# A change to a kernel

A Trainium2 kernel in raw Bass. Each change is traced through the code before it is run; then its result is given, and at the end why.

## The inputs

From the reference program:

~~~python
kernel_name = 'mk_lm_tower_d1_tok_ids2048_r4_0bc050'
~~~

The reference program's inputs, by name, type and shape:

~~~text
x: int32 [4, 512]
L0_tok_Wq: float32 [4, 512, 128]
L0_tok_Wk: float32 [4, 512, 128]
L0_attn_wq: float32 [512, 512]
L0_attn_wk: float32 [64, 512]
L0_attn_wv: float32 [64, 512]
L0_attn_wo: float32 [512, 512]
L0_attn_bq: float32 [512]
L0_attn_bk: float32 [64]
L0_attn_bv: float32 [64]
L0_ffn_ln1_w: float32 [512]
L0_ffn_ln2_w: float32 [512]
L0_ffn_wq: float32 [512, 2048]
L0_ffn_wk: float32 [512, 512]
L0_ffn_wv: float32 [512, 512]
L0_ffn_wo: float32 [2048, 512]
L0_ffn_qnorm_w: float32 [2048]
L0_ffn_knorm_w: float32 [512]
L0_ffn_router_w: float32 [512, 8]
L0_ffn_router_bias: float32 [8]
L0_ffn_wg: float32 [8, 512, 256]
L0_ffn_wu: float32 [8, 512, 256]
L0_ffn_wd: float32 [8, 256, 512]
~~~

## The kernel

This version passes the check below. Parts that the changes do not touch are left out, as marked.

~~~python
from contextlib import ExitStack
import concourse.bass as bass
import numpy as np
from concourse import mybir
F32 = mybir.dt.float32
F32R = mybir.dt.float32r
I32 = mybir.dt.int32
ALU = mybir.AluOpType
ACT = mybir.ActivationFunctionType
AX_X = mybir.AxisListType.X
P = 128
BATCH, SEQ, D = 4, 512, 512
# ... lines 13 to 20 left out
    def sb(self, name, shape, dt=F32):
        return self.ctx.enter_context(self.nc.sbuf_tensor(f"{self.stage}_{name}", shape, dt))
# ... lines 23 to 31 left out
def token_stage(nc, H, const, tok_w, ids_dram, pe_dram, iota_dram):
# ... lines 33 to 38 left out
    with ExitStack() as ctx:
# ... lines 40 to 68 left out
        w_in, w_hi, w_lo, w_now = m.sem("w_in"), m.sem("w_hi"), m.sem("w_lo"), m.sem("w_now")
# ... lines 70 to 74 left out
        waited = m.sem("waited")
# ... lines 76 to 84 left out
        def _(sp):
# ... lines 86 to 88 left out
            sp.dma_start(W[:], tok_w.rearrange("l (t p) n -> p l t n", p=P)).then_inc(w_in, 16)
        @block.gpsimd
        def _(pool):
            pool.wait_ge(w_in, 16)
            pool.tensor_copy(W_h[:].bitcast(F32R), W[:]).then_inc(w_hi, 1)
            pool.wait_ge(w_hi, 1)
            pool.tensor_tensor(W_l[:], W[:], W_h[:], ALU.subtract).then_inc(w_lo, 1)
            for t in range(TILES):
                pool.wait_ge(enc_hi, t + 1)
                pool.tensor_tensor(E_l[:, t], H[:, t], E_h[:, t].bitcast(F32), ALU.subtract).then_inc(enc_lo, 1)
            pool.wait_ge(w_lo, 1)
            with pool.Fori(0, TOK_LAYERS) as l:
# ... lines 101 to 103 left out
                for u in range(U):
# ... lines 105 to 107 left out
                    pool.tensor_tensor(E_l[:, t], H[:, t], E_h[:, t].bitcast(F32), ALU.subtract).then_inc(enc_lo, 1)
        @block.tensor
        def _(pe):
            pe.wait_ge(const_ready, 32)
            def transposes(l, b):
                pe.wait_ge(enc, l * U + QT * (b + 1))
                for t in range(DT):
                    x = b * (DT + 2) + t
                    pe.wait_ge(x_lo, l * X + older(x))
                    for j in range(QT):
                        mm = pe.transpose(X_bank[x % 2][:, bass.ts(j, P)], H[:, b * QT + j, bass.ts(t, P)], ident[:])
                    mm.then_inc(x_done, 1)
            def projections(l, b):
                if b == 0:
                    pe.wait_ge(w_now, l * 2 + 2)
                for r in range(2):
                    x = b * (DT + 2) + DT + r
                    pe.wait_ge(x_lo, l * X + b * (DT + 2) + DT)
                    for t in range(DT):
                        c = bass.ts(r, TOK_DQK)
# ... lines 128 to 130 left out
            def score(l, u):
# ... lines 132 to 135 left out
                product(pe, S_bank[u % 2][:, 0:n], (QK_h[b % 2][:, 0, bass.ts(q, P)], QK_l[b % 2][:, 0, bass.ts(q, P)]),
                        (QK_h[b % 2][:, 1, 0:n], QK_l[b % 2][:, 1, 0:n]), True, True).then_inc(s_done, 1)
            def turn(l, u):
# ... lines 139 to 141 left out
                for k in range(q + 1):
                    mm = pe.transpose(T_bank[u % 2][:, bass.ts(k, P)], Pr[u % 2][:, bass.ts(k, P)], ident[:])
                mm.then_inc(pt_done, 1)
            def apply(l, u):
# ... lines 146 to 149 left out
                for k in range(q + 1):
                    mm = product(pe, O_bank[u % 2][:], (PT_h[u % 2][:, bass.ts(k, P)], PT_l[u % 2][:, bass.ts(k, P)]),
# ... lines 152 to 168 left out
        def _(act):
            for t in range(TILES):
                act.wait_ge(enc, t + 1)
                act.copy(E_h[:, t], H[:, t]).then_inc(enc_hi, 1)
            def take(l, x):
# ... lines 174 to 176 left out
                act.copy(to, X_bank[x % 2][:]).then_inc(x_hi, 1)
# ... lines 178 to 184 left out
            def turned(l, u):
# ... lines 186 to 189 left out
                act.copy(PT_h[u % 2][:, 0:n], T_bank[u % 2][:, 0:n]).then_inc(pt_hi, 1)
            def encoded(l, u):
                b, q = unit(u)
                act.wait_ge(enc, l * U + TILES + u + 1)
                act.copy(E_h[:, b * QT + q], H[:, b * QT + q]).then_inc(enc_hi, 1)
# ... lines 195 to 211 left out
        def _(dve):
# ... lines 213 to 220 left out
            def take(l, x):
# ... lines 222 to 225 left out
                dve.tensor_tensor(lo, X_bank[x % 2][:], h.bitcast(F32), ALU.subtract).then_inc(x_lo, 1)
# ... lines 227 to 235 left out
            def turned(l, u):
# ... lines 237 to 241 left out
                dve.tensor_tensor(PT_l[u % 2][:, 0:n], T_bank[u % 2][:, 0:n], PT_h[u % 2][:, 0:n].bitcast(F32),
                                  ALU.subtract).then_inc(pt_lo, 1)
# ... lines 244 to 265 left out
def attn_project(nc, H, const, Q_jobs, K_jobs, V_jobs, w_dram, b_dram, cos_dram, sin_dram):
    HQ, HKV, DH = 16, 2, 32
    ROT = (HQ + HKV) * DH
    N = ROT + HKV * DH
    NQ = HQ * DH
    EPS = 1e-5
    ident, _, const_ready = const
    with ExitStack() as ctx:
# ... lines 274 to 294 left out
        w_in, tabs_in, w_hi, w_lo = m.sem("w_in"), m.sem("tabs_in"), m.sem("w_hi"), m.sem("w_lo")
# ... lines 296 to 298 left out
        waited = m.sem("waited")
# ... lines 300 to 303 left out
        def _(sp):
            sp.dma_start(W[:], w_dram.rearrange("(t p) n -> p t n", p=P)).then_inc(w_in, 16)
# ... lines 306 to 309 left out
        def _(pool):
            pool.wait_ge(w_in, 16)
            pool.wait_ge(w_hi, 1)
            pool.tensor_tensor(W_l[:], W[:], W_h[:].bitcast(F32), ALU.subtract).then_inc(w_lo, 1)
            pool.wait_ge(tabs_in, 48)
            def turn(b, j):
# ... lines 316 to 319 left out
                for half in range(2):
                    sn = sin[:, j, bass.ts(half, DH // 2)].unsqueeze(1).to_broadcast([P, HQ + HKV, DH // 2])
# ... lines 322 to 326 left out
        def _(pe):
            pe.wait_ge(const_ready, 32)
            def transposes(b, j):
                pe.wait_ge(ln, b * (4 * QT) + 4 * j + 4)
                pe.wait_ge(xt_lo, b * QT + older(j))
                for t in range(DT):
                    mm = pe.transpose(X_bank[j % 2][:, bass.ts(t, P)], XN[j % 2][:, bass.ts(t, P)], ident[:])
                mm.then_inc(xt_done, 1)
            def products(b, j):
                pe.wait_ge(xt_lo, b * QT + j + 1)
                pe.wait_ge(biased, b * (3 * QT) + 3 * older(j))
                for bank, lo, hi, done in ((Q_bank, 0, NQ, q_done), (KV_bank, NQ, N, kv_done)):
                    for t in range(DT):
                        mm = product(pe, bank[j % 2][:, 0:hi - lo], (XT_h[j % 2][:, bass.ts(t, P)], XT_l[j % 2][:, bass.ts(t, P)]),
                                     (W_h[:, t, lo:hi], W_l[:, t, lo:hi]), t == 0, t == DT - 1)
                    mm.then_inc(done, 1)
            pe.wait_ge(w_lo, 1)
# ... lines 344 to 350 left out
        def _(act):
            act.wait_ge(w_in, 16)
            act.copy(W_h[:], W[:]).then_inc(w_hi, 1)
            act.wait_ge(eps_ok, 1)
            with act.Fori(0, BATCH) as b:
                for j in range(QT):
# ... lines 357 to 360 left out
                    act.copy(XT_h[j % 2][:], X_bank[j % 2][:]).then_inc(xt_hi, 1)
        @block.vector
        def _(dve):
            dve.memset(eps[:], EPS).then_inc(eps_ok, 1)
            dve.wait_ge(tabs_in, 48)
            def normalise(b, j):
# ... lines 367 to 377 left out
                dve.tensor_scalar(XN[j % 2][:], H[:, t].rearrange("p o d -> p (o d)"), mv[:, 0:1], rstd[:, 0:1],
                                  ALU.subtract, ALU.mult).then_inc(ln, 1)
            def lower(b, j):
                dve.wait_ge(xt_hi, b * QT + j + 1)
                dve.tensor_tensor(XT_l[j % 2][:], X_bank[j % 2][:], XT_h[j % 2][:].bitcast(F32), ALU.subtract).then_inc(xt_lo, 1)
            def rotate(b, j):
                jobs = bass.ds(b * HKV, HKV)
                by_job = lambda x: x.rearrange("p (g c) -> p g c", g=HKV)
                cs = cos[:, j].unsqueeze(1).to_broadcast([P, HQ + HKV, DH])
# ... lines 387 to 400 left out
            with dve.Fori(0, BATCH) as b:
                for s in range(QT + 1):
                    if s < QT:
                        normalise(b, s)
                        lower(b, s)
                    if s >= 1:
                        rotate(b, s - 1)
def attn_attend(nc, H, const, Q_jobs, K_jobs, V_jobs, wo_dram):
    HQ, HKV, DH = 16, 2, 32
    R = HQ // HKV
    SIDE = P // DH
    HALVES = R // SIDE
    SCALE = DH ** -0.5
    JOBS = BATCH * HKV
    U = R * QT
# ... lines 416 to 420 left out
    EVENTS = [(QT * h - 3, "q", h % R) for h in range(1, R + 1)] + [(U - 2, "k", 0)]
# ... lines 422 to 425 left out
    with ExitStack() as ctx:
        m = Stage(nc, ctx, "at")
        Wo = m.sb("Wo", [P, HQ // SIDE, D])
        Wo_h = m.sb("Wo_h", [P, HQ // SIDE, D], F32R)
        Wo_l = m.sb("Wo_l", [P, HQ // SIDE, D], F32R)
        q_in = [m.sb(f"q_in{i}", [P, QT, P]) for i in range(2)]
# ... lines 432 to 445 left out
        w_in, w_hi, w_lo = m.sem("w_in"), m.sem("w_hi"), m.sem("w_lo")
        q_ready, k_ready, v_ready = m.sem("q_ready"), m.sem("k_ready"), m.sem("v_ready")
        op_done, op_hi, op_lo = m.sem("op_done"), m.sem("op_hi"), m.sem("op_lo")
# ... lines 449 to 451 left out
        waited = m.sem("waited")
# ... lines 453 to 459 left out
        def _(sp):
            sp.dma_start(Wo[:], wo_dram.rearrange("(g p) n -> p g n", p=P)).then_inc(w_in, 16)
        @block.gpsimd
        def _(pool):
            def bring_queries(job, h):
                src = Q_jobs[:, bass.ds(job, 1), :, bass.ts(h, DH)].rearrange("p o j c -> p (o j) c")
                pool.tensor_copy(q_in[h % 2][:].rearrange("p j (r c) -> p j r c", r=SIDE),
                                 src.unsqueeze(2).to_broadcast([P, QT, SIDE, DH])).then_inc(q_ready, 1)
            def bring_keys(job):
                src = K_jobs[:, bass.ds(job, 1)].rearrange("p o j c -> p (o j) c")
                pool.tensor_copy(k_in[:].rearrange("p j (r c) -> p j r c", r=SIDE),
                                 src.unsqueeze(2).to_broadcast([P, QT, SIDE, DH])).then_inc(k_ready, 1)
            def slot(i, s):
                for e, far, what, h in events(s):
                    before = BEFORE if what == "k" else R if h == 0 else h if h >= 3 else h - 1
                    pool.wait_ge(op_done, positive((i + far) * NE + before))
                    job = i + far + (h == 0)
                    if not isinstance(job, int):
                        job = job % JOBS
                    if what == "q":
                        bring_queries(job, h)
                    else:
                        bring_keys(job)
            bring_keys(0)
            bring_queries(0, 0)
            pool.wait_ge(w_in, 16)
            pool.wait_ge(w_hi, 1)
            pool.tensor_tensor(Wo_l[:], Wo[:], Wo_h[:].bitcast(F32), ALU.subtract).then_inc(w_lo, 1)
            for s in range(-LEAD, 0):
                slot(0, s)
            with pool.Fori(0, JOBS) as i:
                pool.wait_ge(pv_done, i * HALVES)
                pool.tensor_copy(V[:].unsqueeze(1), V_jobs[:, bass.ds(i, 1)]).then_inc(v_ready, 1)
                for s in range(U):
                    slot(i, s)
        @block.tensor
        def _(pe):
            pe.wait_ge(const_ready, 32)
            def transposed(src):
                for j in range(QT):
                    mm = pe.transpose(X_bank[:, bass.ts(j, P)], src[:, j], ident[:])
                mm.then_inc(op_done, 1)
            def operand(i, e, what, h):
                if what == "k":
                    pe.wait_ge(k_ready, i + 2)
                else:
                    pe.wait_ge(q_ready, i * R + (h or R) + 1)
                pe.wait_ge(op_lo, i * NE + BEFORE + e)
                transposed(k_in if what == "k" else q_in[h % 2])
            def score(i, w):
                h, q = w // QT % R, QT - 1 - w % QT
                n = width(w)
                pe.wait_ge(op_lo, (i + w // U) * NE + BEFORE + h)
                pe.wait_ge(s_masked, positive(i * U + w - 1))
                pe.matmul(S_bank[w % 2][:, 0:n], Q_s[h % 2][:, bass.ts(q, P)], K_s[:, 0:n], start=True, stop=True)\
                  .then_inc(s_done, 1)
            def turn(i, w):
                pe.wait_ge(p_norm, i * U + w + 1)
                pe.wait_ge(pt_ok, positive(i * U + w - 1))
                for k in range(width(w) // P):
                    mm = pe.transpose(T_bank[w % 2][:, bass.ts(k, P)], Pr[w % 4][:, bass.ts(k, P)], ident[:])
# ... lines 521 to 531 left out
            def out(i, g, f, j):
                pe.wait_ge(o_lo, i * HALVES + f + 1)
                pe.wait_ge(added, i * HALVES * QT + max(f * QT + j - 1, 0))
                w = bass.ds(g * HALVES + f, 1)
                product(pe, Y_bank[j % 2][:], (O_h[:, bass.ts(j, P)], O_l[:, bass.ts(j, P)]),
                        (Wo_h[:, w].rearrange("p o n -> p (o n)"), Wo_l[:, w].rearrange("p o n -> p (o n)")),
                        True, True).then_inc(wo_done, 1)
            def slot(i, g, s):
                score(i, s + LEAD)
                if s + TURN >= 0:
                    turn(i, s + TURN)
                for e, far, what, h in events(s):
                    operand(i + far, e, what, h)
                if s >= 0:
                    f, at = divmod(s, SIDE * QT)
                    for k in KEY_TILES.get(at, ()):
                        apply(i, f, k)
                    if at in OUT_TILES:
                        out(i, g, f, OUT_TILES[at])
            pe.wait_ge(k_ready, 1)
            transposed(k_in)
            pe.wait_ge(q_ready, 1)
            pe.wait_ge(op_lo, 1)
            transposed(q_in[0])
            for s in range(-LEAD, 0):
                slot(0, 0, s)
            pe.wait_ge(w_lo, 1)
            with pe.Fori(0, BATCH) as b:
                with pe.Fori(0, HKV) as g:
                    for s in range(U):
                        slot(b * HKV + g, g, s)
        def stacked(what, h):
            return Q_s[h % 2] if what == "q" else K_s
        @block.scalar
        def _(act):
            def upper(n, what, h):
                act.wait_ge(op_done, n)
                act.copy(stacked(what, h)[:], X_bank[:]).then_inc(op_hi, 1)
            def exps(i, w):
                n = width(w)
                act.wait_ge(s_masked, i * U + w + 1)
                act.wait_ge(rden_ok, positive(i * U + w - 3))
                act.activation(Pr[w % 4][:, 0:n], Pr[w % 4][:, 0:n], ACT.Exp, bias=least[:, w % 4:w % 4 + 1],
                               scale=-1.0, accum_out=den[:, w % 4:w % 4 + 1]).then_inc(p_done, 1)
            def turned(i, w):
                r, q = w // QT % R, QT - 1 - w % QT
                act.wait_ge(pt_done, i * U + w + 1)
                act.wait_ge(pv_done, i * HALVES + max(w // (SIDE * QT) - 1, 0))
                act.copy(PT[r // SIDE][:, r % SIDE, 0:q + 1, bass.ts(q, P)], T_bank[w % 2][:, 0:P * (q + 1)].rearrange("p (k n) -> p k n", n=P))\
                   .then_inc(pt_ok, 1)
            def slot(i, s):
                if s + TURN >= 0:
                    turned(i, s + TURN)
                for e, far, what, h in events(s):
                    if what == "k":
                        act.wait_ge(s_done, (i + far) * U + U)
                    upper((i + far) * NE + BEFORE + e + 1, what, h)
                if s >= 0 and s % (SIDE * QT) == O_HI:
                    f = s // (SIDE * QT)
                    act.wait_ge(pv_done, i * HALVES + f + 1)
                    act.wait_ge(wo_done, (i * HALVES + f) * QT)
                    act.copy(O_h[:], O_bank[:]).then_inc(o_hi, 1)
                exps(i, s + LEAD)
            upper(1, "k", 0)
            upper(2, "q", 0)
            act.wait_ge(w_in, 16)
            act.copy(Wo_h[:], Wo[:]).then_inc(w_hi, 1)
            for s in range(-LEAD, 0):
                slot(0, s)
            with act.Fori(0, JOBS) as i:
                for s in range(U):
                    slot(i, s)
        @block.vector
        def _(dve):
            dve.wait_ge(const_ready, 32)
            def lower(n, what, h):
                dve.wait_ge(op_hi, n)
                x = stacked(what, h)
                parts = (slice(2 * DH, 4 * DH),) if what == "q" else (slice(DH, 2 * DH), slice(3 * DH, 4 * DH))
                for rows in parts:
                    last = dve.tensor_tensor(x[rows], X_bank[rows], x[rows].bitcast(F32), ALU.subtract)
                last.then_inc(op_lo, 1)
# ... lines 614 to 625 left out
                dve.reciprocal(rden[:, one], den[:, one]).then_inc(rden_ok, 1)
                dve.wait_ge(rden_ok, i * U + w + 1)
                dve.tensor_scalar(Pr[w % 4][:, 0:n], Pr[w % 4][:, 0:n], rden[:, one], None, ALU.mult).then_inc(p_norm, 1)
            def slot(i, b, s):
                mask_scores(i, s + LEAD)
                for e, far, what, h in events(s):
                    lower((i + far) * NE + BEFORE + e + 1, what, h)
                if s >= 0 and s % (SIDE * QT) == O_LO:
                    dve.wait_ge(o_hi, i * HALVES + s // (SIDE * QT) + 1)
                    dve.tensor_tensor(O_l[:], O_bank[:], O_h[:].bitcast(F32), ALU.subtract).then_inc(o_lo, 1)
                if s + LEAD - 1 >= 0:
                    normalise(i, s + LEAD - 1)
                if s > 0 and s % (SIDE * QT) - 1 in OUT_TILES:
                    j = OUT_TILES[s % (SIDE * QT) - 1]
                    x = H[:, bass.ds(b * QT + j, 1)].rearrange("p o d -> p (o d)")
                    dve.wait_ge(wo_done, (i * HALVES + s // (SIDE * QT)) * QT + j + 1)
                    dve.tensor_tensor(x, Y_bank[j % 2][:], x, ALU.add).then_inc(added, 1)
            lower(1, "k", 0)
            lower(2, "q", 0)
            for s in range(-LEAD, 0):
                slot(0, 0, s)
            with dve.Fori(0, BATCH) as b:
                with dve.Fori(0, HKV) as g:
                    for s in range(U):
                        slot(b * HKV + g, b, s)
def block_project(nc, H, const, h_dram, q_dram, k_dram, v_dram, w_dram, ln1_dram, norm_dram, cos_dram, sin_dram):
    HQ, HKV, DH, RD = 16, 4, 128, 64
    NQ, NK = HQ * DH, HKV * DH
    N = NQ + 2 * NK
    ROT = NQ + NK
    CH = N // D
    LN_EPS, RMS_EPS = 1e-5, 1e-6
    ORDER = (4, 0, 1, 2, 3, 5)
    ident, _, const_ready = const
    with ExitStack() as ctx:
        m = Stage(nc, ctx, "bp")
# ... lines 662 to 672 left out
        rc = m.sb("rc", [P, HQ + HKV, RD])
        rs = m.sb("rs", [P, HQ + HKV, RD])
# ... lines 675 to 682 left out
        w_in = [m.sem(f"w_in{i}") for i in range(2)]
        w_hi, w_lo, tabs_in, saved = m.sem("w_hi"), m.sem("w_lo"), m.sem("tabs_in"), m.sem("saved")
# ... lines 685 to 690 left out
        waited = m.sem("waited")
# ... lines 692 to 696 left out
        q_view = q_dram.rearrange("(b g) (j p) n -> b j p g n", b=BATCH, p=P)
# ... lines 698 to 700 left out
        def _(sp):
            for i, c in enumerate(ORDER):
                if i >= 2:
                    sp.wait_ge(w_lo, i - 1)
                sp.dma_start(W[i % 2], w_dram[:, bass.ts(c, D)].rearrange("(t p) n -> p t n", p=P)).then_inc(w_in[i % 2], 16)
# ... lines 706 to 711 left out
            with sp.Fori(0, BATCH) as b:
                for j in range(QT):
# ... lines 714 to 716 left out
                    for view, lo, hi in ((q_view, 0, NQ), (k_view, NQ, ROT), (v_view, ROT, N)):
                        sp.dma_start(view[bass.ds(b, 1), j].rearrange("o p g n -> p (o g) n"),
                                     r[:, lo:hi].rearrange("p (g n) -> p g n", g=HKV)).then_inc(stored[j % 2], 16)
# ... lines 720 to 722 left out
        def _(pool):
            for i, c in enumerate(ORDER):
                w = bass.ts(c, D)
                pool.wait_ge(w_hi, i + 1)
                pool.tensor_tensor(W_l[:, :, w], W[i % 2], W_h[:, :, w].bitcast(F32), ALU.subtract).then_inc(w_lo, 1)
            pool.wait_ge(tabs_in, 64)
            with pool.Fori(0, BATCH) as b:
                for j in range(QT):
# ... lines 731 to 734 left out
                    for half in range(2):
                        sn = sin[:, j, bass.ts(half, RD // 2)].unsqueeze(1).to_broadcast([P, HQ + HKV, RD // 2])
                        pool.tensor_tensor(o[:, :, half], x[:, :, 1 - half], sn, ALU.mult).then_inc(turned, 1)
        @block.tensor
        def _(pe):
            pe.wait_ge(const_ready, 32)
            def transposes(b, j):
                pe.wait_ge(ln, b * (7 * QT) + 7 * j + 7)
                pe.wait_ge(xt_lo, b * QT + (j - 1 if j else 0))
                for t in range(DT):
                    mm = pe.transpose(X_bank[j % 2][:, bass.ts(t, P)], XN[:, bass.ts(t, P)], ident[:])
                mm.then_inc(xt_done, 1)
            def products(b, j, again):
                pe.wait_ge(xt_lo, b * QT + j + 1)
                for i, c in enumerate(ORDER):
                    if not again:
                        pe.wait_ge(w_lo, i + 1)
# ... lines 752 to 755 left out
                    for t in range(DT):
                        mm = product(pe, C_bank[c][:], (XT_h[j % 2][:, bass.ts(t, P)], XT_l[j % 2][:, bass.ts(t, P)]),
                                     (W_h[:, t, bass.ts(c, D)], W_l[:, t, bass.ts(c, D)]), t == 0, t == DT - 1)
# ... lines 759 to 770 left out
        def _(act):
            def halve(i):
                act.wait_ge(w_in[i % 2], 16 * (i // 2 + 1))
                act.copy(W_h[:, :, bass.ts(ORDER[i], D)], W[i % 2]).then_inc(w_hi, 1)
            act.wait_ge(eps_ok, 2)
            def norms(b, j):
# ... lines 777 to 786 left out
                act.copy(XT_h[j % 2][:], X_bank[j % 2][:]).then_inc(xt_hi, 1)
            def squares(b, j):
                for i, c in enumerate(ORDER):
                    act.wait_ge(c_done, b * (CH * QT) + CH * j + i + 1)
                    if c == 5:
# ... lines 792 to 795 left out
                        act.copy(raw[j % 2][:, ROT:N], C_bank[c][:]).then_inc(v_out, 1)
# ... lines 797 to 824 left out
        def _(dve):
# ... lines 826 to 829 left out
            def norms(b, j):
# ... lines 831 to 840 left out
                dve.tensor_scalar(x, x, mv[:, 0:1], rstd[:, 0:1], ALU.subtract, ALU.mult).then_inc(ln, 1)
# ... lines 842 to 849 left out
                dve.tensor_tensor(XT_l[j % 2][:], X_bank[j % 2][:], XT_h[j % 2][:].bitcast(F32), ALU.subtract).then_inc(xt_lo, 1)
            def leave(b, j):
                r = raw[j % 2]
                dve.wait_ge(stored[j % 2], b * (16 * 3 * QT // 2) + 16 * 3 * (j // 2))
                for i, c in enumerate(ORDER[:5]):
                    w = norm[:, bass.ts(c, D)]
                    dve.wait_ge(squared, b * (5 * QT) + 5 * j + i + 1)
                    if c == 4:
# ... lines 858 to 860 left out
                        dve.scalar_tensor_tensor(out=r[:, bass.ts(c, D)], in0=C_bank[c][:], scalar=rstd[:, 3:4], in1=w,
                                                 op0=ALU.mult, op1=ALU.mult).then_inc(left, 1)
                    else:
                        dve.tensor_tensor(r[:, bass.ts(c, D)], C_bank[c][:], w, ALU.mult).then_inc(left, 1)
                dve.wait_ge(q_std, b * QT + j)
                dve.reduce_sum(ssqs[:], ssq[:], AX_X).then_inc(q_inv, 1)
                cs = cos[:, j].unsqueeze(1).to_broadcast([P, HQ + HKV, RD])
# ... lines 868 to 881 left out
            for j in range(QT):
                if j + 1 < QT:
                    norms(BATCH - 1, j + 1)
                leave(BATCH - 1, j)
def block_attend(nc, X1, const, q_dram, k_dram, v_dram, wo_dram):
    HQ, HKV, DH = 16, 4, 128
    R = HQ // HKV
    SCALE = float(DH) ** -0.5
    JOBS = BATCH * HKV
    U = R * QT
    ident, mask, const_ready = const
    LEAD, TURN = 13, 10
    APPLY = 5
    KEY_TILES = {3: (0,), 0: (1,), 1: (2, 3)}
# ... lines 896 to 901 stand in the diff
    PRIOR = (0, 1, 3, 4, 2)
    def positive(n):
# ... lines 904 to 910 stand in the diff
        k_in = m.sb("k_in", [P, QT, P])
        v_in = m.sb("v_in", [P, QT, P])
        Q_h = [m.sb(f"Q_h{i}", [P, SEQ], F32R) for i in range(2)]
        Q_l = [m.sb(f"Q_l{i}", [P, SEQ], F32R) for i in range(2)]
        K_h, K_l = m.sb("K_h", [P, SEQ], F32R), m.sb("K_l", [P, SEQ], F32R)
        V_h, V_l = m.sb("V_h", [P, QT, P], F32R), m.sb("V_l", [P, QT, P], F32R)
        Pr = [m.sb(f"Pr{i}", [P, SEQ]) for i in range(4)]
        PT_h = [m.sb(f"PT_h{i}", [P, QT, SEQ], F32R) for i in range(2)]
        PT_l = [m.sb(f"PT_l{i}", [P, QT, SEQ], F32R) for i in range(2)]
        O_h = m.sb("O_h", [P, R, SEQ], F32R)
        O_l = m.sb("O_l", [P, R, SEQ], F32R)
        least, den, rden = m.sb("least", [P, 4]), m.sb("den", [P, 4]), m.sb("rden", [P, 4])
        S_bank = [m.bank(f"S_bank{i}") for i in range(2)]
        T_bank = [m.bank(f"T_bank{i}") for i in range(2)]
# ... lines 925 to 927 left out
        w_in = [m.sem(f"w_in{i}") for i in range(2)]
        w_hi, w_lo = m.sem("w_hi"), m.sem("w_lo")
        q_loaded = [m.sem(f"q_loaded{i}") for i in range(2)]
        k_loaded, v_loaded = m.sem("k_loaded"), m.sem("v_loaded")
        v_hi, v_lo, half_applied = m.sem("v_hi"), m.sem("v_lo"), m.sem("half_applied")
        op_done, op_hi, op_lo = m.sem("op_done"), m.sem("op_hi"), m.sem("op_lo")
        s_done, s_masked, p_done, rden_ok, p_norm = m.sem("s_done"), m.sem("s_masked"), m.sem("p_done"), m.sem("rden_ok"), m.sem("p_norm")
        pt_done, pt_hi, pt_lo, pv_done = m.sem("pt_done"), m.sem("pt_hi"), m.sem("pt_lo"), m.sem("pv_done")
        o_hi, o_lo, wo_done, added = m.sem("o_hi"), m.sem("o_lo"), m.sem("wo_done"), m.sem("added")
        waited = m.sem("waited")
        block = ctx.enter_context(nc.Block())
        def width(w):
            return P * (QT - w % QT)
        def events(s):
            far, unit = divmod(s + LEAD, U)
# ... lines 943 to 957 stand in the diff
                job = i if h else i + 1
                sp.dma_start(q_in[h % 2][:], blocked(q_dram, job % JOBS, h * P, P)).then_inc(q_loaded[h % 2], 16)
            with sp.Fori(0, JOBS) as i:
                query_load(i, 0)
                query_load(i, 1)
                sp.wait_ge(op_done, i * NE + PRIOR[4])
                sp.dma_start(k_in[:], blocked(k_dram, (i + 1) % JOBS, 0, P)).then_inc(k_loaded, 16)
                sp.wait_ge(v_lo, (i + 1) * 2)
                sp.dma_start(v_in[:], blocked(v_dram, (i + 1) % JOBS, 0, P)).then_inc(v_loaded, 16)
                query_load(i, 2)
                query_load(i, 3)
            for e in range(3):
                query_load(JOBS, e)
            for loaded, n in ((k_loaded, JOBS + 1), (v_loaded, JOBS + 1), (q_loaded[0], 2 * JOBS + 2), (q_loaded[1], 2 * JOBS + 2)):
# ... lines 972 to 986 stand in the diff
        @block.tensor
        def _(pe):
            pe.wait_ge(const_ready, 32)
            def transposed(src):
                for j in range(QT):
                    mm = pe.transpose(X_bank[:, bass.ts(j, P)], src[:, j], ident[:])
                mm.then_inc(op_done, 1)
            def operand(i, e, what, h):
                if what == "k":
                    pe.wait_ge(k_loaded, i * 16 + 32)
                else:
                    pe.wait_ge(q_loaded[h % 2], i * 32 + {1: 16, 2: 32, 3: 32, 0: 48}[h])
                pe.wait_ge(op_lo, i * NE + BEFORE + e)
                transposed(k_in if what == "k" else q_in[h % 2])
            def score(i, w):
                h, q = w // QT % R, QT - 1 - w % QT
                n = width(w)
                pe.wait_ge(op_lo, (i + w // U) * NE + BEFORE + h)
                pe.wait_ge(s_masked, positive(i * U + w - 1))
                product(pe, S_bank[w % 2][:, 0:n], (Q_h[h % 2][:, bass.ts(q, P)], Q_l[h % 2][:, bass.ts(q, P)]),
                        (K_h[:, 0:n], K_l[:, 0:n]), True, True).then_inc(s_done, 1)
            def turn(i, w):
                pe.wait_ge(p_norm, i * U + w + 1)
                pe.wait_ge(pt_lo, positive(i * U + w - 1))
                for k in range(width(w) // P):
                    mm = pe.transpose(T_bank[w % 2][:, bass.ts(k, P)], Pr[w % 4][:, bass.ts(k, P)], ident[:])
                mm.then_inc(pt_done, 1)
            def apply(i, hw, k):
                if k == 0:
                    pe.wait_ge(pt_lo, i * U + QT * (hw + 1))
                    pe.wait_ge(o_lo, i * R + hw)
                if k in (0, 2):
                    pe.wait_ge(v_lo, (i + hw // R) * 2 + k // 2 + 1)
                w = slice(k * P, SEQ)
                mm = product(pe, O_bank[:, w], (V_h[:, k], V_l[:, k]), (PT_h[hw % 2][:, k, w], PT_l[hw % 2][:, k, w]),
                             k == 0, k == QT - 1)
                if k == 1:
                    mm.then_inc(half_applied, 1)
# ... lines 1025 to 1030 stand in the diff
                    w = bass.ds(g * R + h, 1)
                    mm = product(pe, Y_bank[j % 2][:], (O_h[:, h, bass.ts(j, P)], O_l[:, h, bass.ts(j, P)]),
                                 (Wo_h[:, w].rearrange("p o n -> p (o n)"), Wo_l[:, w].rearrange("p o n -> p (o n)")),
                                 h == 0, h == R - 1)
                mm.then_inc(wo_done, 1)
            def slot(i, g, s):
                score(i, s + LEAD)
                if s + TURN >= 0:
                    turn(i, s + TURN)
                for e, far, what, h in events(s):
                    operand(i + far, e, what, h)
                if s + APPLY >= 0:
                    for k in KEY_TILES.get(s % QT, ()):
                        apply(i, (s + APPLY) // QT, k)
                if s in OUT_TILES:
                    out(i, g, OUT_TILES[s])
            pe.wait_ge(k_loaded, 16)
            transposed(k_in)
            pe.wait_ge(q_loaded[0], 16)
            pe.wait_ge(op_lo, 1)
# ... lines 1051 to 1057 stand in the diff
                        slot(b * HKV + g, g, s)
            for key_tile in range(1, QT):
                apply(JOBS - 1, (U - 1 + APPLY) // QT, key_tile)
        def halves(what, h):
            return (Q_h[h % 2][:], Q_l[h % 2][:]) if what == "q" else (K_h[:], K_l[:])
        @block.scalar
        def _(act):
            def upper(n, what, h):
                act.wait_ge(op_done, n)
                act.copy(halves(what, h)[0], X_bank[:]).then_inc(op_hi, 1)
            def values(i, half):
                w = bass.ts(half, QT // 2)
                act.wait_ge(v_loaded, i * 16 + 16)
                act.wait_ge(pv_done if half else half_applied, i * R)
                act.copy(V_h[:, w], v_in[:, w]).then_inc(v_hi, 1)
# ... lines 1073 to 1078 left out
            def turned(i, w):
                hw, q = w // QT, QT - 1 - w % QT
                act.wait_ge(pt_done, i * U + w + 1)
                act.wait_ge(pv_done, positive(i * R + hw - 1))
                act.copy(PT_h[hw % 2][:, 0:q + 1, bass.ts(q, P)], T_bank[w % 2][:, 0:P * (q + 1)].rearrange("p (k n) -> p k n", n=P))\
                   .then_inc(pt_hi, 1)
            def slot(i, s):
                if s + TURN >= 0:
                    turned(i, s + TURN)
                for e, far, what, h in events(s):
                    if what == "k":
                        act.wait_ge(s_done, (i + far) * U + U)
                    upper((i + far) * NE + BEFORE + e + 1, what, h)
                if s in VALUES:
                    values(i + 1, VALUES[s])
                if s + SPLIT >= 0 and (s + SPLIT) % QT == 0:
                    hw = (s + SPLIT) // QT
                    act.wait_ge(pv_done, i * R + hw + 1)
                    act.wait_ge(wo_done, (i + hw // R) * QT)
                    act.copy(O_h[:, hw % R], O_bank[:]).then_inc(o_hi, 1)
                exps(i, s + LEAD)
            upper(1, "k", 0)
# ... lines 1101 to 1111 stand in the diff
        @block.vector
        def _(dve):
            def lower(n, what, h):
                hi, lo = halves(what, h)
                dve.wait_ge(op_hi, n)
                dve.tensor_tensor(lo, X_bank[:], hi.bitcast(F32), ALU.subtract).then_inc(op_lo, 1)
            def mask_scores(i, w):
                n = width(w)
                dve.wait_ge(s_done, i * U + w + 1)
                dve.wait_ge(pt_done, positive(i * U + w - 3))
                dve.sem_inc(waited, 1)
                dve.tensor_tensor_reduce(out=Pr[w % 4][:, 0:n], in0=S_bank[w % 2][:, 0:n], in1=mask[:, SEQ - n:SEQ],
                                         scale=-SCALE, scalar=-MASKED, op0=ALU.add, op1=ALU.min,
                                         accum_out=least[:, w % 4:w % 4 + 1]).then_inc(s_masked, 1)
            def normalise(i, w):
# ... lines 1127 to 1132 left out
            def turned(i, w):
                hw, q = w // QT, QT - 1 - w % QT
                dve.wait_ge(pt_hi, i * U + w + 1)
                to = (slice(None), slice(0, q + 1), bass.ts(q, P))
                dve.tensor_tensor(PT_l[hw % 2][to], T_bank[w % 2][:, 0:P * (q + 1)].rearrange("p (k n) -> p k n", n=P),
                                  PT_h[hw % 2][to].bitcast(F32), ALU.subtract).then_inc(pt_lo, 1)
            def slot(i, b, s):
                mask_scores(i, s + LEAD)
                if s + TURN >= 0:
                    turned(i, s + TURN)
                for e, far, what, h in events(s):
                    lower((i + far) * NE + BEFORE + e + 1, what, h)
                if s + LEAD - 1 >= 0:
                    normalise(i, s + LEAD - 1)
                if s + SPLIT >= 0 and (s + SPLIT) % QT == 0:
                    hw = (s + SPLIT) // QT
                    dve.wait_ge(o_hi, i * R + hw + 1)
                    dve.tensor_tensor(O_l[:, hw % R], O_bank[:], O_h[:, hw % R].bitcast(F32), ALU.subtract).then_inc(o_lo, 1)
                if s - 1 in OUT_TILES:
                    j = OUT_TILES[s - 1]
                    x = X1[:, bass.ds(b * QT + j, 1)].rearrange("p o d -> p (o d)")
                    dve.wait_ge(wo_done, i * QT + j + 1)
                    dve.tensor_tensor(x, Y_bank[j % 2][:], x, ALU.add).then_inc(added, 1)
            dve.wait_ge(const_ready, 32)
            lower(1, "k", 0)
            lower(2, "q", 0)
            for s in range(-LEAD, 0):
                slot(0, 0, s)
            with dve.Fori(0, BATCH) as b:
                with dve.Fori(0, HKV) as g:
                    for s in range(U):
                        slot(b * HKV + g, b, s)
def route(nc, H, const, h_dram, T_h, T_l, comb, ln2_dram, router_dram, rbias_dram, before_dram):
    E = 8
    TOPK = 2
    RMS_EPS = 1e-6
    ident, _, const_ready = const
    with ExitStack() as ctx:
        m = Stage(nc, ctx, "ro")
        ln2 = m.sb("ln2", [P, D])
        Wr = m.sb("Wr", [P, DT, E])
        rbias = m.sb("rbias", [P, E])
        before = m.sb("before", [P, E, E])
# ... lines 1176 to 1190 left out
        waited = m.sem("waited")
# ... lines 1192 to 1209 left out
        def _(pe):
            pe.wait_ge(const_ready, 32)
            pe.wait_ge(tabs_in, 64)
            with pe.Fori(0, BATCH) as b:
                for s in range(QT + 1):
                    if s < QT:
# ... lines 1216 to 1218 left out
                        for t in range(DT):
                            mm = pe.transpose(X_bank[j % 2][:, bass.ts(t, P)], XN[j % 2][:, bass.ts(t, P)], ident[:])
                        mm.then_inc(xt_done, 1)
                    if s >= 1:
# ... lines 1223 to 1227 left out
                        for t in range(DT):
                            mm = pe.matmul(L_bank[:, bass.ts(j, E)], XT[j % 2][:, bass.ts(t, P)], Wr[:, t], start=t == 0, stop=t == DT - 1)
                        mm.then_inc(l_done, 1)
        @block.scalar
        def _(act):
            act.wait_ge(eps_ok, 1)
            with act.Fori(0, BATCH) as b:
                for j in range(QT):
# ... lines 1236 to 1243 left out
                    act.copy(T_h[:, :, bass.ds(n * P, P)], X_bank[j % 2][:].rearrange("p (t n) -> p t n", n=P)).then_inc(xt_hi, 1)
# ... lines 1245 to 1248 left out
        def _(dve):
# ... lines 1250 to 1265 left out
            def lower(b, j):
                n = b * QT + j
                w = bass.ds(n * P, P)
                x = X_bank[j % 2][:].rearrange("p (t n) -> p t n", n=P)
                dve.wait_ge(xt_hi, n + 1)
                dve.tensor_tensor(T_l[:, :, w], x, T_h[:, :, w].bitcast(F32), ALU.subtract).then_inc(xt_lo, 1)
                dve.wait_ge(l_done, b * QT + older(j))
                dve.tensor_copy(XT[j % 2][:], X_bank[j % 2][:]).then_inc(xt_lo, 1)
# ... lines 1274 to 1303 left out
            with dve.Fori(0, BATCH) as b:
                for s in range(QT + 1):
                    if s < QT:
                        normalise(b, s)
                    if s >= 1:
                        lower(b, s - 1)
                select(b)
def experts(nc, H, T_h, T_l, comb, out, wg_dram, wu_dram, wd_dram):
    E, I = 8, 256
# ... lines 1313 to 1317 left out
    with ExitStack() as ctx:
# ... lines 1319 to 1332 left out
        w_in, wd_in = [m.sem(f"w_in{i}") for i in range(2)], m.sem("wd_in")
        w_hi, w_lo = m.sem("w_hi"), m.sem("w_lo")
        g_done, u_done, gated, acted, a_hi, a_lo = (m.sem(x) for x in ("g_done", "u_done", "gated", "acted", "a_hi", "a_lo"))
        y_done, added, stored = m.sem("y_done"), m.sem("added"), m.sem("stored")
        waited = m.sem("waited")
# ... lines 1338 to 1343 left out
        def _(sp):
            with sp.Fori(0, E + 1) as e:
                sp.wait_ge(w_lo, e * 2)
                for i, w in enumerate((wg_dram, wu_dram)):
                    sp.dma_start(Win[:, :, bass.ts(i, I)], w[bass.ds(e % E, 1)].rearrange("o (t p) i -> p (o t) i", p=P)).then_inc(w_in[i], 16)
                sp.dma_start(Wdin[:], wd_dram[bass.ds(e % E, 1)].rearrange("o (t p) n -> p (o t) n", p=P)).then_inc(wd_in, 16)
            for in_sem in (*w_in, wd_in):
                sp.wait_ge(in_sem, 16 * (E + 1))
            for c in range(CHUNKS):
                sp.wait_ge(added, (E - 1) * TILES + CT * (c + 1))
                sp.dma_start(out[bass.ts(c, 512)].rearrange("(t p) d -> p t d", p=P), H[:, bass.ts(c, CT)]).then_inc(stored, 16)
            sp.wait_ge(stored, 16 * CHUNKS)
        @block.gpsimd
        def _(pool):
            def halve(e, x):
                pool.wait_ge(w_hi, e * 2 + 1)
                pool.tensor_tensor(W_l[x][:], Win[:], W_h[x][:].bitcast(F32), ALU.subtract).then_inc(w_lo, 1)
                pool.wait_ge(w_hi, e * 2 + 2)
                pool.tensor_tensor(Wd_l[x][:], Wdin[:], Wd_h[x][:].bitcast(F32), ALU.subtract).then_inc(w_lo, 1)
            def lower(u, n):
                for i in range(IT):
                    pool.wait_ge(a_hi, n * IT + i + 1)
                    pool.tensor_tensor(A_l[u % 2][:, i], act_[i][:], A_h[u % 2][:, i].bitcast(F32), ALU.subtract).then_inc(a_lo, 1)
            halve(0, 0)
            with pool.Fori(0, E // PAIR) as k:
                for u in range(U):
                    lower(u, k * U + u)
# ... lines 1371 to 1373 left out
        def _(act):
            def halve(k, x):
                e, y = k * PAIR + x, x % PAIR
                act.wait_ge(w_in[0], e * 16 + 16)
                act.wait_ge(w_in[1], e * 16 + 16)
                act.copy(W_h[y][:], Win[:]).then_inc(w_hi, 1)
                act.wait_ge(wd_in, e * 16 + 16)
                act.copy(Wd_h[y][:], Wdin[:]).then_inc(w_hi, 1)
            halve(0, 0)
            with act.Fori(0, E // PAIR) as k:
                for u in range(U):
# ... lines 1385 to 1389 left out
                    for i in range(IT):
                        act.wait_ge(acted, k * (U * IT) + u * IT + i + 1)
                        act.copy(A_h[u % 2][:, i], act_[i][:]).then_inc(a_hi, 1)
# ... lines 1393 to 1415 left out
        def _(pe):
            def gate_up(k, u):
                x, c = u // CHUNKS, u % CHUNKS
                w = bass.ts(c, 512)
                if c == 0:
                    pe.wait_ge(w_lo, k * (2 * PAIR) + 2 * x + 2)
# ... lines 1422 to 1429 left out
            def down(k, u):
                x = u // CHUNKS
                pe.wait_ge(a_lo, k * (U * IT) + u * IT + IT)
                for j in range(CT):
                    pe.wait_ge(added, k * NY + max(u * CT + j + 1 - CT, 0))
                    for i in range(IT):
                        mm = product(pe, Y_bank[j][:], (A_h[u % 2][:, i, bass.ts(j, P)], A_l[u % 2][:, i, bass.ts(j, P)]),
# ... lines 1437 to 1444 left out
def bass_lm_tower(nc, ids, tok_w, attn_w, attn_b, attn_wo, ln1, ln2, blk_w, blk_norm, blk_wo, router, rbias, wg, wu, wd,
                  pos, iota, ident_d, mask_d, cos32, sin32, cos64, sin64, before, out):
    h_dram = nc.dram_tensor("h_saved", [P, TILES, D], F32, kind="Internal").ap()
    q_dram = nc.dram_tensor("q_rows", [16, SEQ, 512], F32, kind="Internal").ap()
    k_dram = nc.dram_tensor("k_rows", [16, SEQ, 128], F32, kind="Internal").ap()
    v_dram = nc.dram_tensor("v_rows", [16, SEQ, 128], F32, kind="Internal").ap()
    with ExitStack() as ctx:
# ... lines 1452 to 1467 left out
        block_project(nc, H, const, h_dram, q_dram, k_dram, v_dram, blk_w, ln1, blk_norm, cos64, sin64)
        block_attend(nc, H, const, q_dram, k_dram, v_dram, blk_wo)
# ... lines 1470 to 1525 left out
~~~

## The check

Each version is built for the chip and then run in the instruction-level simulator with its race detector on. The run must end, and the outputs must be finite and agree with the reference within bounds. A version can fail by a data race, a semaphore race, a deadlock, NaN or inf, wrong values, a read of memory that it has not written, or a refusal by the build. The simulator fills memory that was never written with NaN and refuses most reads of bytes that still belong to an earlier tile.

## Change 1, to the kernel above

~~~diff
--- before.py
+++ after.py
@@ -896,6 +896,7 @@
     SPLIT = 2
     VALUES = {9: 0, 10: 1}
     OUT_TILES = {11: 0, 12: 1, 13: 2, 14: 3}
+    WEIGHTS, RELOADS = {-12: 0, -11: 1, -5: 2, -2: 3}, {-8: 2, -7: 3}
     EVENTS = [(1, "q", 1), (5, "q", 2), (9, "q", 3), (13, "q", 0), (14, "k", 0)]
     NE = len(EVENTS)
     BEFORE = 2
@@ -904,7 +905,7 @@
         return max(n, 0) if isinstance(n, int) else n
     with ExitStack() as ctx:
         m = Stage(nc, ctx, "ba")
-        Wo = [m.sb(f"Wo{i}", [P, D]) for i in range(2)]
+        Wo = [m.sb(f"Wo{i}", [P, R, D]) for i in range(2)]
         Wo_h = m.sb("Wo_h", [P, HQ, D], F32R)
         Wo_l = m.sb("Wo_l", [P, HQ, D], F32R)
         q_in = [m.sb(f"q_in{i}", [P, QT, P]) for i in range(2)]
@@ -943,15 +944,14 @@
             return [(e, far, what, h) for e, (at, what, h) in enumerate(EVENTS) if at == unit]
         def blocked(dram, job, lo, n):
             return dram[bass.ds(job, 1), :, lo:lo + n].rearrange("o (j p) n -> p (o j) n", p=P)
+        wo_view = wo_dram.rearrange("(g h p) n -> g p h n", g=HKV, p=P)
         @block.sync
         def _(sp):
             sp.dma_start(k_in[:], blocked(k_dram, 0, 0, P)).then_inc(k_loaded, 16)
             sp.dma_start(q_in[0][:], blocked(q_dram, 0, 0, P)).then_inc(q_loaded[0], 16)
             sp.dma_start(v_in[:], blocked(v_dram, 0, 0, P)).then_inc(v_loaded, 16)
-            for h in range(HQ):
-                if h >= 2:
-                    sp.wait_ge(w_lo, h - 1)
-                sp.dma_start(Wo[h % 2][:], wo_dram[bass.ts(h, P)]).then_inc(w_in[h % 2], 16)
+            for g in range(2):
+                sp.dma_start(Wo[g][:], wo_view[g]).then_inc(w_in[g], 16)
             def query_load(i, e):
                 h = EVENTS[e][2]
                 sp.wait_ge(op_done, i * NE + PRIOR[e])
@@ -972,15 +972,16 @@
                 sp.wait_ge(loaded, 16 * n)
         @block.gpsimd
         def _(pool):
-            for h in range(HQ):
-                pool.wait_ge(w_hi, h + 1)
-                pool.tensor_tensor(Wo_l[:, h], Wo[h % 2][:], Wo_h[:, h].bitcast(F32), ALU.subtract).then_inc(w_lo, 1)
             def values(i, half):
                 w = bass.ts(half, QT // 2)
                 pool.wait_ge(v_hi, i * 2 + half + 1)
                 pool.tensor_tensor(V_l[:, w], v_in[:, w], V_h[:, w].bitcast(F32), ALU.subtract).then_inc(v_lo, 1)
             for half in range(2):
                 values(0, half)
+            for g in range(HKV):
+                w = bass.ts(g, R)
+                pool.wait_ge(w_hi, g + 1)
+                pool.tensor_tensor(Wo_l[:, w], Wo[g % 2][:], Wo_h[:, w].bitcast(F32), ALU.subtract).then_inc(w_lo, 1)
             with pool.Fori(0, JOBS) as i:
                 for half in range(2):
                     values(i + 1, half)
@@ -1025,6 +1026,7 @@
                 if k == QT - 1:
                     mm.then_inc(pv_done, 1)
             def out(i, g, j):
+                pe.wait_ge(w_lo, HKV)
                 pe.wait_ge(o_lo, i * R + R)
                 pe.wait_ge(added, i * QT + max(j - 1, 0))
                 for h in range(R):
@@ -1051,7 +1053,6 @@
             transposed(q_in[0])
             for s in range(-LEAD, 0):
                 slot(0, 0, s)
-            pe.wait_ge(w_lo, HQ)
             with pe.Fori(0, BATCH) as b:
                 with pe.Fori(0, HKV) as g:
                     for s in range(U):
@@ -1101,11 +1102,16 @@
             upper(2, "q", 0)
             for half in range(2):
                 values(0, half)
-            for h in range(HQ):
-                act.wait_ge(w_in[h % 2], 16 * (h // 2 + 1))
-                act.copy(Wo_h[:, h], Wo[h % 2][:]).then_inc(w_hi, 1)
             for s in range(-LEAD, 0):
                 slot(0, s)
+                if s in RELOADS:
+                    g = RELOADS[s]
+                    act.wait_ge(w_lo, g - 1)
+                    act.dma_start(Wo[g % 2][:], wo_view[g]).then_inc(w_in[g % 2], 16)
+                if s in WEIGHTS:
+                    g = WEIGHTS[s]
+                    act.wait_ge(w_in[g % 2], 16 * (g // 2 + 1))
+                    act.copy(Wo_h[:, bass.ts(g, R)], Wo[g % 2][:]).then_inc(w_hi, 1)
             with act.Fori(0, JOBS) as i:
                 for s in range(U):
                     slot(i, s)
~~~

### Trace

1. The hunks in order.
- Constants: WEIGHTS {-12:0, -11:1, -5:2, -2:3} and RELOADS {-8:2, -7:3} are added.
- `Wo` grows from two [P, D] buffers to two [P, R, D].
- `wo_view` is a DRAM view "g p h n". SP now loads only groups 0 and 1, and its `sp.wait_ge(w_lo, h - 1)` waits vanish.
- Pool runs values(0, half) first, then four group subtractions (w_hi in, w_lo out).
- PE: `wait_ge(w_lo, HKV)` moves into `out`, and the wait before the loops goes.
- ScalarE: the 16 weight copies leave the spot before the prologue. The prologue slots now hold copies and two DMAs.

2. Shapes. `wo_view[g]` takes rows (g h p) with g=4, p=128, so h=4 and the view is [128, 4, 512], matching `Wo[g][:]`. Group g holds heads 4g..4g+3, and `Wo_h[:, bass.ts(g, R)]` covers the same four. PE reads `g * R + h`. The mapping agrees.

3. Space per partition. Wo 16 KiB, Wo_h and Wo_l 64, q_in/k_in/v_in 8, Q 8, K 4, V 4, Pr 8, PT 32 and O 16 make 160 KiB. H adds 32, and ident and mask about 2.5, for roughly 195 KiB. The Trainium skill's SBUF page gives about 208 usable. The printed total leaves room.

4. Does a reload overwrite a `Wo` slot in use? Group 0: ScalarE waits w_in[0] >= 16 at s=-12 and copies, w_hi=1. Pool waits w_hi 1 and subtracts, w_lo=1. At s=-8 ScalarE has `wait_ge(w_lo, 1)` before loading group 2 into Wo[0], so both readers are finished. Group 3 waits w_lo 2 and uses Wo[1] likewise. At s=-5 and s=-2 the copies wait for 32. The first 16 of each semaphore was awaited before the second DMA was issued, so the counts cannot mix. All closed by `act.wait_ge(w_lo, g - 1)`.

5. Could the prologue deadlock? PE applies tile 0 at s=-5 with v_lo >= 1. Pool now runs values(0, ...) before the weights, and ScalarE supplies v_hi before its slots. ScalarE at s=-2 waits pv_done 1, which PE gives at s=-3. Group 3 is copied after that slot. `out` first occurs at s=11 and waits w_lo 4, which needs nothing from PE beyond the prologue. No cycle. Since w_lo 4 follows all w_hi, Wo_h and Wo_l are both ordered before `out`.

6. What did the removed SP waits order? Formerly SP waited w_lo up to 14 before the query loads. The w_lo increments followed ScalarE weight copies, and those stood after `upper(2, "q", 0)`, which waits op_done 2. So SP entered its loop only with both initial transposes finished. Now SP issues two weight DMAs and goes straight to `query_load(0, 0)`.

7. Query loads for i=0. PRIOR is (0, 1, 3, 4, 2).
- e=0: h=1, buffer q_in[1], op_done >= 0. Nothing has read or written it before. Fine.
- e=1: h=2, buffer q_in[0], op_done >= 1.

PE's initial order is `transposed(k_in)`, making op_done 1, then the waits on q_loaded[0] 16 and op_lo 1, then `transposed(q_in[0])`, making op_done 2. Does op_done >= 1 cover the read of q_in[0]? It covers only the keys.

8. Does the constant work in steady state? Operations number 1:k, 2:q0, 3:q1, 4:q2, 5:q3, 6:q0', 7:k'. For i=1, e=1 the wait is 5+1=6, which is q0', the former contents of q_in[0]. This is correct. For i=15 it is 76, again a q0. Only the initial pair is reversed (k before q0), so i=0 would need 2. The old w_lo waits supplied exactly that.

9. Is there another edge for i=0? Between `transposed(k_in)` and `transposed(q_in[0])`, PE must wait for op_lo 1, meaning a ScalarE copy and a VectorE subtraction. In that span SP passes op_done >= 1 and issues the DMA of head 2 into q_in[0]. The printed query_load body has just one wait, then the job line and the `dma_start`. Nothing orders that write after PE's read.

10. The other loads. k_in waits op_done 2, after k. v_in waits v_lo 2, after Pool's reads, and Pool's wait on v_hi covers ScalarE's. e=2 waits 3 (q1 read from q_in[1]), and e=3 waits 4 (q2 read from q_in[0]). These hold.

11. The same missing edge has two companions. The initial load of q_in[0] and the head-2 load are not ordered by SP: the Trainium skill's DMA page says two DMAs on one queue are not ordered in completion. Both also increment q_loaded[0], so PE's wait for 16 could be filled by parts of either. The semaphore question depends on the detector's view. The read of q_in[0] against the DMA write is unordered either way.

12. Weighing. Weight staging holds up. The fault is the dropped SP wait, which leaves `sp.wait_ge(op_done, i * NE + PRIOR[e])` at 1 for the first reuse of q_in[0]. The forecast is a data race on q_in[0], between the head-2 load and either PE's transpose of head 0 or the first load. A semaphore race on q_loaded[0] is the next candidate, and wrong values after that.

Verdict before the run: it fails with a data race (chance of passing: 5 in 100).

### Result

The version failed with a data race.

~~~text
RaceCondition: Single-core race (core 0)
WRITE(ba_q_in0) without proper synchronization with prior op WRITE(ba_q_in0) that updates ba_q_loaded0 to 16, but this WRITE only waited on ba_q_loaded0 >= 0. Both are SDMA packets (numbered per (queue, engine) ring, over the whole run, in the order their producers registered them): prior is packets on HWDGE queue of SP (qSPDynamicHW) engines 0,1,2,3,4,5,6,7,8,9,10,11,12,13,14,15 (#71 on engine 0); current is packets on HWDGE queue of SP (qSPDynamicHW) engines 0,1,2,3,4,5,6,7,8,9,10,11,12,13,14,15 (#76 on engine 0): same ring (engine 0), but no packet from #71 up to (not including) #76 carries [cut]
Prior Instruction I-6094 :  SP DMACopy out=[dt.float32@ba_q_in0_set:[[512, 128], [128, 4], [1, 128]]] in=[dt.float32@q_rows_set:[[512, 128], [65536, 4], [1, 128]]] queue=qSPDynamicHW mode=Copy oob_is_err=True cce_op=AluOpType.bypass single_packet=False ant_dge_precooked=True  update:S[ba_q_loaded0]+=16
Current Instruction I-6120 :  SP DMACopy out=[dt.float32@ba_q_in0_set:[[512, 128], [128, 4], [1, 128]], R64[SP_bcreg0_lo:SP_bcreg0_hi]] in=[dt.float32@q_rows_set:R[SP_tmp_6118][[512, 128], [65536, 4], [1, 128]], R64[SP_bcreg0_lo:SP_bcreg0_hi]] queue=qSPDynamicHW mode=Copy oob_is_err=True cce_op=AluOpType.bypass single_packet=False ant_dge_precooked=True  update:S[ba_q_loaded0]+=16
~~~

## Trying a fix

Steps 6 to 9 and 11 found it: I-6094 is the first load of q_in[0], I-6120 head 2's, 16 each on ba_q_loaded0. A repair must cover PE's second transpose; one wait for BEFORE ahead of SP's loop does so and leaves PRIOR, correct at the other reuses, alone.

~~~diff
--- before.py
+++ after.py
@@ -953,4 +953,5 @@
             for g in range(2):
                 sp.dma_start(Wo[g][:], wo_view[g]).then_inc(w_in[g], 16)
+            sp.wait_ge(op_done, BEFORE)
             def query_load(i, e):
                 h = EVENTS[e][2]
~~~

PE reaches op_done 2 only after waiting for q_loaded[0] at 16 and reading q_in[0], so both the write and the increment of head 2's load follow. Those transposes need only loads SP issues before the new wait, hence no cycle. No space or count changes. The reloads, v_in and k_in already have their waits. What remains is a second fault in the moved weight work or in left-out lines. Chance of passing: 90 in 100.

The patched version passed the check.

The run confirms that the wait for `BEFORE` ends the race and that no second fault shows in the moved weight work; the patched version was not run on a chip. It cures the fault and keeps the whole change. It gives up one overlap: head 1's first load, into the unused `q_in[1]`, now waits as well. The same wait between `query_load(i, 0)` and `query_load(i, 1)` would spare that load, and later trips would find it already met; no run tested that.

## Why change 1 failed

An early count must stand for the operation that last read the buffer, or for one ordered after it, unless that read is already ordered before the overwrite in another way. `sp.wait_ge(op_done, i * NE + PRIOR[e])` gives that from i=1 on, but at i=0, e=1 it asks for 1, the key transpose. Before the change the removed `sp.wait_ge(w_lo, h - 1)` hid this.

A chip is exposed too: the Trainium skill's DMA page says an earlier DMA on the same queue may not have finished writing, and nothing in the failing version orders PE's read before the overwrite. Not run on a chip.

The trace in hindsight. The forecast was right. Steps 6 to 9 decided it. The message settles step 12's doubt over the pair: it names the two loads, the second of the two offered. PE's read against the head-2 load is equally unordered in the code, though not reported. Step 11's second hazard, two loads in flight both counting on `q_loaded[0]`, is closed by the patched version too, because the head-2 load is issued only after PE saw 16. The build accepted the total of step 3.

To carry over. When a change removes an engine's waits for one buffer, recheck what that engine issues later, for other buffers too, against the waits that remain. Do the first trip by hand, naming which operation each early count stands for, since the prologue order may differ from the steady one.
